# A change to a kernel

A Trainium2 kernel in raw Bass. Each change is traced through the code before it is run; then its result is given, and at the end why.

## The inputs

From the reference program:

~~~python
kernel_name = 'mk_gps_d2_gnn_r32_1842f0'
~~~

The reference program's inputs, by name, type and shape:

~~~text
x: float32 [625, 1024]
src: int32 [10625]
dst: int32 [10625]
edge_weight: float32 [10625]
L0_gnn_W: float32 [1024, 1024]
L0_mix_gamma1: float32 [1024]
L0_mix_beta1: float32 [1024]
L0_mix_wq: float32 [1024, 16, 64]
L0_mix_wk: float32 [1024, 16, 64]
L0_mix_wv: float32 [1024, 16, 64]
L0_mix_wo: float32 [16, 64, 1024]
L0_mix_w1: float32 [1024, 128]
L0_mix_b1: float32 [128]
L0_mix_w2: float32 [128, 1024]
L0_mix_b2: float32 [1024]
L0_ffn_gate_w: float32 [1024, 8]
L0_ffn_gate_up_w: float32 [8, 1024, 128]
L0_ffn_down_w: float32 [8, 64, 1024]
L1_gnn_rms_w: float32 [1024]
L1_gnn_W_down: float32 [1024, 256]
L1_gnn_Wl: float32 [256, 256]
L1_gnn_Wr: float32 [256, 256]
L1_gnn_att: float32 [4, 64]
L1_gnn_W_up: float32 [256, 1024]
L1_mix_Wq: float32 [1024, 1024]
L1_mix_Wk: float32 [1024, 1024]
L1_mix_Wv: float32 [1024, 1024]
L1_mix_Wo: float32 [1024, 1024]
L1_mix_bo: float32 [1024]
L1_mix_proj: float32 [266, 64]
L1_ffn_gate_w: float32 [16, 1024]
L1_ffn_We1: float32 [16, 511, 1024]
L1_ffn_be1: float32 [16, 511]
L1_ffn_We3: float32 [16, 511, 1024]
L1_ffn_be3: float32 [16, 511]
L1_ffn_We2: float32 [16, 1023, 512]
L1_ffn_be2: float32 [16, 1023]
L1_ffn_Ws1: float32 [1023, 1024]
L1_ffn_bs1: float32 [1023]
L1_ffn_Ws3: float32 [1023, 1024]
L1_ffn_bs3: float32 [1023]
L1_ffn_Ws2: float32 [1023, 1024]
L1_ffn_bs2: float32 [1023]
~~~

## The kernel

This version passes the check below. Parts that the changes do not touch are left out, as marked.

~~~python
from contextlib import ExitStack
import concourse.bass as bass
from concourse import mybir
F32 = mybir.dt.float32
BF16 = mybir.dt.bfloat16
F32R = mybir.dt.float32r
F16 = mybir.dt.float16
I32 = mybir.dt.int32
ACT = mybir.ActivationFunctionType
ALU = mybir.AluOpType
AX = mybir.AxisListType
P = 128
N = 625
T = 5
R = N // T
D = 1024
K = D // P
HALF = 512
HEADS, DH = 16, 64
EB = 85
# ... lines 21 to 23 left out
HID = GH * GD
NE0, FF0 = 8, 64
NE1, INTER = 16, 512
SLOTS_W = 6
BLK, SMALL = 128, 64
# ... lines 29 to 33 left out
class Steps:
    def __init__(self, sem):
        self.sem, self.n = sem, 0
    def mark(self, ins, by=1):
# ... lines 38 to 40 left out
class Router:
    def __init__(self, sb, scope, name, ne):
        self.p = sb(name + "_p", [R, T, ne], scope=scope)
        self.left = sb(name + "_left", [R, T, ne], scope=scope)
        self.key = sb(name + "_key", [R, T, ne], scope=scope)
        self.hot = sb(name + "_hot", [R, 2, T, ne], scope=scope)
        self.hit = sb(name + "_hit", [R, T, ne], scope=scope)
        self.w = sb(name + "_w", [R, T, ne], scope=scope)
        self.top = sb(name + "_top", [R, 2, T], scope=scope)
        self.sum = sb(name + "_sum", [R, T], scope=scope)
        self.pick = sb(name + "_pick", [R, T], scope=scope)
        self.rank = sb(name + "_rank", [R, ne], scope=scope)
class Ring:
    def __init__(self, banks, filled, emptied):
        self.banks, self.filled, self.emptied = banks, filled, emptied
        self.made = self.taken = 0
    def produce(self, pe):
        if self.made >= len(self.banks):
            pe.wait_ge(self.emptied, self.made - len(self.banks) + 1)
        self.made += 1
        return self.banks[(self.made - 1) % len(self.banks)]
    def consume(self, eng):
        self.taken += 1
        eng.wait_ge(self.filled, self.taken)
        return self.banks[(self.taken - 1) % len(self.banks)]
    def wait_empty(self, eng):
        if self.made:
            eng.wait_ge(self.emptied, self.made)
class Weights:
    def __init__(self, ring, loaded):
        self.ring, self.loaded = ring, loaded
        self.sources, self.slot_of, self.issued, self.taken, self.freed = [], [], 0, 0, []
    def loads(self, slot, n):
        return self.slot_of[:n].count(slot)
    def issue(self, sp, until=None):
        while self.issued < (len(self.sources) if until is None else until):
            n, src = self.issued, self.sources[self.issued]
            slot = self.slot_of[n]
            if self.loads(slot, n):
                last = max(m for m in range(n) if self.slot_of[m] == slot)
                if last >= len(self.freed):
                    break
                sp.wait_ge(*self.freed[last])
            sp.dma_start(self.ring[:, slot, 0:src.shape[1]], src).then_inc(self.loaded[slot], 16)
            self.issued += 1
    def free(self, sem, value):
        self.freed.append((sem, value))
    def take(self, pe):
        slot = self.slot_of[self.taken]
# ... lines 90 to 95 stand in the diff
    ctx = ExitStack()
    with ctx:
        def sem(name):
            return ctx.enter_context(nc.semaphore(name))
        def sb(name, shape, dt=F32, scope=ctx):
            return scope.enter_context(nc.sbuf_tensor(name, shape, dt))
# ... lines 102 to 115 left out
        wring = sb("wring", [P, SLOTS_W, 4096])
# ... lines 117 to 126 left out
        banks = [ctx.enter_context(nc.psum_tensor(f"bank{i}", [P, HALF], F32)) for i in range(8)]
        d_filled, d_emptied = sem("d_filled"), sem("d_emptied")
        s_filled, s_emptied = sem("s_filled"), sem("s_emptied")
        dring = Ring(banks[0:4], d_filled, d_emptied)
        sring = Ring(banks[4:8], s_filled, s_emptied)
        wt = Weights(wring, [sem(f"weights_in_{i}") for i in range(SLOTS_W)])
# ... lines 133 to 139 left out
        wt.sources = (
            [a["L0_W"][i] for i in range(2)] + [a["L0_wq"][i] for i in range(2)]
            + [a["L0_wk"][i] for i in range(2)] + [a["L0_wv"][i] for i in range(2)]
            + [a["L0_wo"][i] for i in range(2)] + [a["L0_mlp"]]
            + [a["L0_gate_up"][i] for i in range(2)] + [a["L0_down"]]
            + [a["L1_gnn_in"]]
# ... lines 146 to 151 left out
        wt.slot_of = ([0, 1, 2, 3, 0, 1, 2, 3, 2, 3, 0, 2, 3, 4, 5] + [n % 3 for n in range(MIX_LOADS, FFN_LOADS)]
                      + [3])
# ... lines 154 to 202 left out
        def pe_transposes(pe, src, chunks=K):
            for k in range(chunks):
# ... lines 205 to 208 left out
                ins.then_inc(ring.filled, 1)
            for g in range(chunks // 4):
# ... lines 211 to 215 left out
                ins.then_inc(ring.filled, 1)
# ... lines 217 to 230 left out
        def pe_turn(pe, src, t, ready):
            pe.wait_ge(normed.sem, ready)
            for g, ring in ((0, dring), (1, sring)):
# ... lines 234 to 236 left out
                ins.then_inc(ring.filled, 1)
# ... lines 238 to 245 left out
        def keep_turned_norm(eng, ring, parity, i, put):
            bank = ring.consume(eng)
            if i < 4:
                put(ln1_t[:, 2 * i + parity, 0:4 * R], bank[:, 0:4 * R], 2 * i + parity).then_inc(ring.emptied, 1)
# ... lines 250 to 270 left out
        def pe_wait_evacuated(pe):
            dring.wait_empty(pe)
            sring.wait_empty(pe)
        def pe_gemm_rows(pe, act_t, halves=2, chunks=K, beside=None, before=None):
            for h in range(halves):
                w = wt.take(pe)
                for t in range(T):
                    if before:
                        before(h * T + t)
                    bank = dring.produce(pe)
                    for k in range(chunks):
                        ins = pe.matmul(bank[0:R, :], act_t[:, k, tok(t)], w[:, k * HALF:(k + 1) * HALF],
                                        start=(k == 0), stop=(k == chunks - 1))
                    ins.then_inc(d_filled, 1)
                    if t == T - 1:
                        wt.free(dring.filled, dring.made)
                    if beside:
                        beside(h * T + t)
        def pe_gemm_cols(pe, act_t, halves=2, chunks=K, ring=dring, beside=None):
            for h in range(halves):
                w = wt.take(pe)
                for m in range(4):
                    for at, n in TOKEN_PIECES:
                        bank = ring.produce(pe)
                        for k in range(chunks):
                            ins = pe.matmul(bank[:, 0:n], w[:, k * HALF + m * P:k * HALF + (m + 1) * P],
                                            act_t[:, k, at:at + n], start=(k == 0), stop=(k == chunks - 1))
                        ins.then_inc(ring.filled, 1)
                    if beside:
                        beside(h, m)
                wt.free(ring.filled, ring.made)
        def pe_gemm_slot(pe, act_t, chunks):
            w = wt.take(pe)
            for h in range(2):
                for t in range(T):
                    bank = dring.produce(pe)
                    for k in range(chunks):
                        ins = pe.matmul(bank[0:R, :], act_t[:, k, tok(t)],
                                        w[:, k * D + h * HALF:k * D + (h + 1) * HALF],
# ... lines 310 to 315 stand in the diff
                    yield t, slice(h * HALF, (h + 1) * HALF), dring.consume(v)[0:R, :]
        def cols_tiles(eng, halves=2, ring=dring):
            for m in range(4 * halves):
                for at, n in TOKEN_PIECES:
                    yield m, slice(at, at + n), ring.consume(eng)[:, 0:n]
# ... lines 321 to 327 left out
        def as_turned(flat):
            return flat[:, 0:K * N].rearrange("p (k n) -> p k n", n=N)
        def as_rows(flat):
            return flat[0:R, 0:T * D].rearrange("r (t d) -> r t d", d=D)
        ln1_t = turned_a
        l0 = scope()
        CH_B = 5
        CHUNKS, CHUNK = EB // CH_B, CH_B * R
        eq_buf = sb("eq_buf", [P, CHUNK + D], scope=l0)
        eq, eq_part = eq_buf[0:R, 0:CHUNK], eq_buf[0:R, CHUNK:2 * CHUNK]
        bcast = eq_buf[0:R, CHUNK:CHUNK + D]
# ... lines 339 to 342 left out
        zeros = eq_buf[:, 0:HALF]
        upper = wring[:, 4:6, :].rearrange("p s c -> p (s c)")
        upper_at = [0]
        def above(floats, rows=R):
            upper_at[0] += floats
            return upper[0:rows, upper_at[0] - floats:upper_at[0]]
        support = above(T * D).rearrange("r (t d) -> r t d", d=D)
        rows_b = above(4 * CHUNK, P).rearrange("p (s k c) -> p s k c", s=2, k=2)
# ... lines 351 to 353 left out
        edge_sums = above(2 * EB).rearrange("r (b k) -> r b k", k=2)
        edge_at = above(EB).bitcast(I32)
        spare_row = above(1, P)
        spare_f = above(1)
# ... lines 358 to 364 stand in the diff
        tokens_in = [sem(f"tokens_in_{t}") for t in range(T)]
        x_in = tokens_in
        ints_in, ids_made, ids_out = sem("ints_in"), Steps(sem("ids_made")), sem("ids_out")
        tables_clear, rows_in = sem("tables_clear"), [sem("rows_in_0"), sem("rows_in_1")]
        chunk_made, dd = sem("chunk_made"), Steps(sem("dd"))
        added = [sem("added_0"), sem("added_1")]
        pairs_in = [sem("pairs_in_0"), sem("pairs_in_1")]
        pairs_summed, pairs_out, adj_turned = sem("pairs_summed"), sem("pairs_out"), sem("adj_turned")
# ... lines 373 to 378 stand in the diff
        vplus = flat_d[0:R, :].rearrange("r (t h d) -> r t h d", t=T, h=HEADS)
        l0.close()
        STAB = 0.001
# ... lines 382 to 387 stand in the diff
            @block.tensor
            def _(pe):
                pe.wait_ge(pool_step.sem, 1)
                pe_keep_busy(pe, 46)
# ... lines 392 to 399 left out
                def turn_norm(n):
                    if n == TURN_NORM_AT:
                        pe.wait_ge(normed.sem, 2 * T)
                    if TURN_NORM_AT <= n < TURN_NORM_AT + 5:
                        i = n - TURN_NORM_AT
                        for parity, ring in ((0, dring), (1, sring)):
                            bank = ring.produce(pe)
                            for j in range(4):
                                t, k = (j, 2 * i + parity) if i < 4 else (4, 4 * parity + j)
                                ins = pe.transpose(bank[:, tok(j)], ln1[:, t, k * P:(k + 1) * P], ident[0:R, 0:R])
                            ins.then_inc(ring.filled, 1)
                def beside(n):
                    turn_next(n)
                    turn_norm(n)
                pe_gemm_rows(pe, xn_t, before=wait_tile, beside=beside)
                pe.wait_ge(d_emptied, dring.made - 1)
# ... lines 416 to 425 stand in the diff
                    for t in range(T):
                        ins = pe.matmul(bank[:, 0:PAIR], kp[:, t, p * P:(p + 1) * P],
                                        vplus[:, t, 2 * p:2 * p + 2, :].rearrange("r h d -> r (h d)"),
                                        start=(t == 0), stop=(t == T - 1))
                    ins.then_inc(d_filled, 1)
                pe_wait_evacuated(pe)
                for t in range(T):
                    for p0, n in GROUPS:
                        bank = dring.produce(pe)
                        for p in range(p0, p0 + n):
                            ins = pe.matmul(bank[0:R, (p - p0) * PAIR:(p - p0 + 1) * PAIR], q_t[:, p, tok(t)],
                                            kvs[:, p, :], start=True, stop=True)
                        ins.then_inc(d_filled, 1)
                pe_wait_evacuated(pe)
                pe_transposes(pe, kp)
                pe_wait_evacuated(pe)
                def turn_adjacency(n):
# ... lines 443 to 446 left out
                    weights = pairs[:, t % 2, 0, :].rearrange("r (n k) -> r n k", k=2)[:, :, 0]
# ... lines 448 to 456 left out
            def _(pool):
# ... lines 458 to 468 left out
                for b in range(EB):
                    if b % CH_B == 0:
                        pool.wait_ge(chunk_made, b // CH_B + 1)
                    if b == 12 * CH_B:
                        pool.wait_ge(d_filled, marks["s1_read"][0] + 1)
                        pool.memset(vplus[:, :, :, DH:DH + 1], 1.0).then_inc(mix_set, 1)
                    if b == (CHUNKS - 1) * CH_B:
                        pool.memset(kvs, 0.0).then_inc(mix_set, 1)
# ... lines 477 to 481 left out
                def load_pairs(t):
                    for k in range(2):
                        pool.dma_start(pairs[:, t % 2, k, :],
                                       tables_d[k][0:N * N, :].rearrange("(d s) k -> d (s k)", s=N)[tok(t), :])\
                            .then_inc(pairs_in[t % 2], 16)
# ... lines 487 to 491 left out
                for t in range(T):
                    pool.wait_ge(pairs_in[t % 2], 32 * (t // 2 + 1))
# ... lines 494 to 496 left out
                    pool.dma_start(pairs_d[tok(t), :], pairs[:, t % 2, 0, :]).then_inc(pairs_out, 16)
# ... lines 498 to 501 left out
            def dve_ids(v):
                def step(ins):
                    ids_made.mark(ins)
                    after(v, ids_made)
                v.wait_ge(ints_in, 64)
# ... lines 507 to 519 left out
            def dve_chunk(v, c):
# ... lines 521 to 524 left out
                v.wait_ge(rows_in[c % 2], 32 * (c // 2 + 1))
# ... lines 526 to 545 left out
            def _(v):
                def copy(o, i):
                    return v.tensor_copy(o, i)
# ... lines 549 to 565 left out
                for n in range(2 * T):
                    t, cols = n % T, slice(n // T * HALF, (n // T + 1) * HALF)
                    v.tensor_copy(support[:, t, cols], dring.consume(v)[0:R, :]).then_inc(d_emptied, 1)
                    if n + 2 < T:
                        keep_turned_rows(v, dring, 0, xn_t, n + 2, copy)
# ... lines 571 to 587 left out
                        dve_chunk(v, n - 2)
                for n, (m, cols, bank) in enumerate(cols_tiles(v)):
                    v.tensor_scalar(q_t[:, m, cols], bank, 0.0, STAB, ALU.max, ALU.add).then_inc(d_emptied, 1)
                    if n == 0:
# ... lines 592 to 604 stand in the diff
                    v.tensor_copy(kvs[0:DH, p, 0:DH + 1], bank[0:DH, 0:DH + 1])
                    v.tensor_copy(kvs[DH:P, p, DH + 1:PAIR], bank[DH:P, DH + 1:PAIR]).then_inc(d_emptied, 1)
                for t in range(T):
                    for p0, n in GROUPS:
# ... lines 609 to 612 left out
                        v.tensor_tensor(kp[:, t, hs.start * DH:hs.stop * DH].rearrange("r (h d) -> r h d", d=DH),
                                        bank[:, :, 0:DH], den[:, hs].unsqueeze(2).to_broadcast([R, 2 * n, DH]),
                                        ALU.mult).then_inc(d_emptied, 1)
                evac_transposes(v, dring, 0, ln1_t, lambda o, i, k: v.tensor_copy(o, i))
                def keep_adjacency(n):
# ... lines 618 to 620 left out
                    v.tensor_copy(adj_t[:, 0:4, tok(t)], dring.consume(v)[0:R, 0:4 * R].rearrange("r (s n) -> r s n", n=R))\
                        .then_inc(d_emptied, 1)
                    v.tensor_copy(adj_t[:, 4, tok(t)], dring.consume(v)[0:R, 0:R]).then_inc(d_emptied, 1)
                dve_add_to_res(v, beside=keep_adjacency)
            @block.scalar
            def _(s):
                def load_rows(c):
                    for k, row in enumerate((pid_d, a["edge_w"])):
                        s.dma_start(rows_b[:, c % 2, k, :], row[:, c * CHUNK:(c + 1) * CHUNK].to_broadcast([P, CHUNK]))\
                            .then_inc(rows_in[c % 2], 16)
# ... lines 631 to 634 left out
                s.dma_start(ints[0:EB, 0:R], a["src_rows"]).then_inc(ints_in, 16)
                s.dma_start(ints[0:EB, P:P + R], a["dst_rows"]).then_inc(ints_in, 16)
                s.dma_start(ints[0:R, 2 * P:2 * P + EB], a["src"]).then_inc(ints_in, 16)
                s.dma_start(ints[0:R, 3 * P:3 * P + EB], a["dst"]).then_inc(ints_in, 16)
                def copy(o, i):
                    return s.activation(o, i, ACT.Copy)
                for t in range(T):
                    act_tile_root(s, t)
                    if t == 1:
                        for kept in range(2):
                            keep_turned_rows(s, sring, 1, xn_t, kept, copy)
                    if t == 2:
                        s.wait_ge(ids_made.sem, 4)
                        s.dma_start(pid_d.rearrange("o (b e) -> (o b) e", e=R), floats[0:EB, 0:R]).then_inc(ids_out, 16)
                for t in range(2, T):
                    keep_turned_rows(s, sring, 1, xn_t, t, copy)
                    if t == 2:
                        s.wait_ge(ids_out, 16)
                        load_rows(0)
                        load_rows(1)
                        act_ln_root(s)
                s.wait_ge(consts_in, 32)
                for i in range(5):
                    next_rows((2 + i,))
# ... lines 659 to 664 stand in the diff
                for t in range(T):
                    for r0, n in ((0, 112), (112, R - 112)):
                        sp.dma_start(support[r0:r0 + n, t, :], a["x"][t * R + r0:t * R + r0 + n, :]).then_inc(x_in[t], 16)
                    if t == 1:
                        wt.issue(sp, until=1)
# ... lines 670 to 675 left out
                wt.issue(sp, until=10)
                sp.wait_ge(pairs_out, 16 * T)
                sp.wait_ge(adj_turned, T)
                wt.issue(sp, until=13)
        mid_t = eq_buf[:, 0:N]
# ... lines 681 to 693 left out
        def spare(name, shape, scope=None):
# ... lines 695 to 698 left out
            flat = wring[0:shape[0], 5, spare_at[0] - size:spare_at[0]]
# ... lines 700 to 704 left out
        x_t, rows = turned_a, as_rows(flat_c)
# ... lines 706 to 726 left out
        def pe_turn_logits(pe, made, bank, flat):
            pe.wait_ge(d_emptied, made)
            for t in range(0, T, 2):
                rows = P if t < T - 1 else SMALL
# ... lines 731 to 733 left out
        def dve_keep_logits(v, flat):
            bank = dring.consume(v)
            for odd in range(2):
                rows, n = slice(odd * SMALL, (odd + 1) * SMALL), (T + 1 - odd) // 2 * R
                ins = v.tensor_copy(flat[rows, 0:n], bank[rows, 0:n])
            ins.then_inc(d_emptied, 1)
        def dve_top2(v, r, ne, call):
            def step(ins):
                dve_step.mark(ins)
                after(v, dve_step)
# ... lines 744 to 747 left out
            v.tensor_tensor(r.p[:], bank, per_row(r.top[:, 0, :]), ALU.subtract).then_inc(d_emptied, 1)
# ... lines 749 to 754 left out
            left = r.p
            for n in range(2):
# ... lines 757 to 761 left out
                if n == 0:
                    step(v.scalar_tensor_tensor(out=r.left[:], in0=r.hot[:, 0, :, :], scalar=-4.0, in1=r.p[:],
                                                op0=ALU.mult, op1=ALU.add))
                    left = r.left
# ... lines 766 to 789 left out
        def carve(floats, rows=R):
# ... lines 791 to 808 left out
        sums = context_flat[:, 0:N]
# ... lines 810 to 833 left out
        def logits_of(v, first):
# ... lines 835 to 841 left out
            v.tensor_reduce(
                logit[:, first:first + GB, :].rearrange("r b h -> r (b h)"),
                lrelu.rearrange("r b (h d) -> r (b h) d", d=GD), AX.X, ALU.add).then_inc(logits_made, 1)
# ... lines 845 to 882 left out
        counts = [flat[:, 0:2 * N].rearrange("r (n k) -> r n k", k=2) for flat in (lrelu_flat, wring[0:R, 2, 2048:])]
# ... lines 884 to 901 left out
        negs_made, ratio_set, features_set = sem("negs_made"), sem("ratio_set"), sem("features_set")
        CH = ((0, MC), (MC, MC), (2 * MC, M - 2 * MC))
        RATIO, EPS_F = float(M) ** -0.5, 1e-4
        UNITS, Q_LAG = HEADS * T, T
# ... lines 906 to 913 stand in the diff
        WEIGH_AT = {2: 0, 3: 1, 5: 2, 6: 3, 7: 4}
        UP_AT = {6: 0, 7: 1, 8: 2, 9: 3}
        def add_up(v, t):
            after(v, dve_step)
# ... lines 918 to 927 left out
        with nc.Block() as block:
            @block.tensor
            def _(pe):
                def agg_tile(n):
                    h, t = agg_order[n]
                    bank = dring.produce(pe)
                    for s in range(T):
                        ins = pe.matmul(bank[0:R, :], adj_t[:, s, tok(t)], support[:, s, h * HALF:(h + 1) * HALF],
# ... lines 936 to 941 left out
                pe_wait_evacuated(pe)
# ... lines 943 to 1029 left out
                def ends(h, m):
# ... lines 1031 to 1033 left out
                    for t in range(T):
                        bank = dring.produce(pe)
                        for side in range(2):
                            for k in range(2):
                                at = K * HID + side * 2 * HID + k * HID
# ... lines 1039 to 1101 left out
                pe_wait_evacuated(pe)
                for u in range(UNITS + Q_LAG + 3):
# ... lines 1104 to 1117 left out
                    if 0 <= k < UNITS:
# ... lines 1119 to 1122 left out
                        at = (t * HEADS + h) * (DH + 1)
                        for c, (m0, m) in enumerate(CH):
                            ins = pe.matmul(banks[4 + h % 2][0:m, c * WIDE:(c + 1) * WIDE], kf[:, k % 2, m0:m0 + m],
                                            v1_flat[:, at:at + WIDE], start=(t == 0 and c == 0), stop=(t == T - 1),
                                            skip_group_check=True)
                        ins.then_inc(hsem["k_used"], 1)
                    q = u - Q_LAG - 3
                    if 0 <= q < UNITS:
# ... lines 1131 to 1136 left out
                        at = t * (DH + 1)
                        for c, (m0, m) in enumerate(CH):
                            ins = pe.matmul(banks[6 + h % 2][0:R, at:at + 2 * (DH + 1)], qf_t[0:m, q % 2, c, :],
                                            context[0:m, h % 2, c, :], start=(c == 0), stop=(c == 2),
                                            skip_group_check=True)
# ... lines 1142 to 1156 left out
                pe_wait_evacuated(pe)
# ... lines 1158 to 1180 left out
                def up_product(t):
                    if t == 0:
                        up.append(wt.take(pe))
                    pe.wait_ge(s_emptied, gat_marks["rows", t])
# ... lines 1185 to 1202 left out
            def _(pool):
                pool_rank(pool, router, NE0, rank_made)
                pool.memset(no_edge[:], NO_EDGE).then_inc(fills_set, 1)
                for t in range(T):
                    pool.wait_ge(normed.sem, LN_MLP + t + 1)
                    pool.dma_start(res[:, t, :], a["x"][tok(t), :], accum_op=ALU.add).then_inc(x_added[t], 16)
# ... lines 1209 to 1228 left out
            def _(v):
# ... lines 1230 to 1238 left out
                def copy(o, i):
                    return v.tensor_copy(o, i)
# ... lines 1241 to 1252 left out
                for kind, n in tile_order:
# ... lines 1254 to 1261 left out
                    v.tensor_tensor(kp[:, n % T, half], bank, bcast[:, half], ALU.add).then_inc(d_emptied, 1)
# ... lines 1263 to 1324 left out
                for n, (at, cols) in enumerate(TOKEN_PIECES):
                    if n == 1:
                        keep_turned_rows(v, dring, 0, x1_t, T - 1, copy)
                    for m in range(2):
                        bank = dring.consume(v)
                        v.tensor_copy(down_t[:, m, at:at + cols], bank[:, 0:cols]).then_inc(d_emptied, 1)
# ... lines 1331 to 1361 left out
                def keep_sums(side):
                    v.wait_ge(squares_used, 4 * side + 4)
                    for n, (at, cols) in enumerate(TOKEN_PIECES):
                        v.tensor_copy(sums[:, at:at + cols], banks[SUMS_BANK[side] + n][:, 0:cols]).then_inc(sums_kept, 1)
# ... lines 1366 to 1374 left out
                for n in range(2 * T):
                    t, cols = n % T, slice(n // T * HALF, (n // T + 1) * HALF)
                    if n == 2 * T - 1:
                        bank = dring.consume(v)[0:R, 0:HEADS]
                        v.tensor_tensor(neg_k[:], neg_k[:], bank.unsqueeze(1).to_broadcast([R, T, HEADS]),
                                        ALU.subtract).then_inc(d_emptied, 1)
                        v.wait_ge(d_emptied, dring.taken)
                        v.sem_inc(negs_made, 1)
                    h0 = cols.start // DH
                    v.tensor_copy(v1[:, t, h0:h0 + HALF // DH, 0:DH],
                                  dring.consume(v)[0:R, :].rearrange("r (h d) -> r h d", d=DH)).then_inc(d_emptied, 1)
                    if n < KMAX_TILES:
                        for u in range(n * KMAX_U, (n + 1) * KMAX_U):
                            product = dring.consume(v)
                            h, t_key = kmax_unit(u)
                            v.tensor_reduce(kmax[:, t_key, h:h + 1], product[0:R, 0:M], AX.X, ALU.max)\
# ... lines 1391 to 1395 left out
                    if n == KMAX_TILES - 1:
                        keep_sums(1)
                        v.wait_ge(d_emptied, dring.taken)
                        v.tensor_reduce(hmax[:], kmax[:].rearrange("r t h -> r h t"), AX.X, ALU.max).then_inc(maxima_made, 1)
                    if n == KMAX_TILES:
                        bank = dring.consume(v)
                        dve_step.mark(v.tensor_reduce(gmax[:], bank[0:HEADS, 0:R], AX.X, ALU.max))
# ... lines 1403 to 1405 left out
                            .then_inc(maxima_made, 1)
                        keep_negs(neg_q)
                    if n in V_GROUP_AT:
                        for _ in edge_logits(v, V_GROUP_AT[n]):
# ... lines 1410 to 1416 stand in the diff
                        pair = top[:, t, h - 1:h + 1]
                        v.tensor_scalar(pair, pair, -1.0, None, ALU.mult).then_inc(tops_made, 1)
                def find_tops(t):
# ... lines 1420 to 1424 left out
                for u in range(UNITS + Q_LAG + 4):
                    q = u - Q_LAG
                    if 0 <= q < UNITS:
                        h, t = q // T, q % T
                        v.wait_ge(hsem["q_prod"], q + 1)
                        dve_step.mark(v.tensor_reduce(q_top[:, q % 2, 0:1], banks[1 + q % 2][0:R, 0:M], AX.X, ALU.max))
                        after(v, dve_step)
                        v.tensor_tensor(q_top[:, q % 2, 1:2], neg_q[:, t, h:h + 1], q_top[:, q % 2, 0:1],
                                        ALU.subtract).then_inc(hsem["q_top_made"], 1)
                    q = u - Q_LAG - 3
                    if 0 <= q < UNITS and q % T == T - 1:
                        h = q // T
                        v.wait_ge(hsem["q_used"], q + 1)
                        rows_o = banks[6 + h % 2][0:R, 0:T * (DH + 1)].rearrange("r (t d) -> r t d", d=DH + 1)
# ... lines 1439 to 1444 left out
                    if 0 <= k < UNITS and k % T == T - 1:
# ... lines 1446 to 1449 left out
                        for c, (m0, m) in enumerate(CH):
                            ins = v.tensor_copy(context[0:m, h % 2, c, 0:DH + 1],
                                                banks[4 + h % 2][0:m, c * WIDE:c * WIDE + DH + 1])
                        ins.then_inc(hsem["ctx_copied"], 1)
                    if u in LATE_STEP_AT:
                        next(late, None)
                for _ in late:
                    pass
# ... lines 1458 to 1464 stand in the diff
                    for h in range(GH):
                        if h % 2 == 0:
                            v.wait_ge(exps_made, 2 * t + h // 2 + 1)
                        soft.mark(v.tensor_tensor_reduce(probs[:, t % 2, h, :], probs[:, t % 2, h, :],
# ... lines 1469 to 1474 left out
                for n, (t, cols, bank) in enumerate(rows_tiles(v)):
# ... lines 1476 to 1491 left out
            def _(s):
# ... lines 1493 to 1501 left out
                def copy(o, i):
                    return s.activation(o, i, ACT.Copy)
# ... lines 1504 to 1519 left out
                def keep_hidden(t):
                    s.activation(x_t[:, 0:4, tok(t)], sring.consume(s)[:, 0:4 * R].rearrange("p (k r) -> p k r", k=4),
                                 ACT.Copy).then_inc(s_emptied, 1)
# ... lines 1523 to 1542 left out
                for buf in (q1_t, k1_t):
                    for m, cols, bank in cols_tiles(s, ring=sring):
                        s.activation(buf[:, m, cols], bank, ACT.Copy, scale=DN).then_inc(s_emptied, 1)
# ... lines 1546 to 1590 left out
                def keep_turned(t):
                    for a in range(T):
                        s.activation(probs_t[:, t % 2, a, :, :], sring.consume(s)[0:R, 0:GH * R]
                                     .rearrange("r (h d) -> r h d", h=GH), ACT.Copy).then_inc(s_emptied, 1)
                def keep_rows(t):
                    s.activation(gat_t[:, :, tok(t)], sring.consume(s)[:, 0:2 * R].rearrange("p (k r) -> p k r", k=2),
                                 ACT.Copy).then_inc(s_emptied, 1)
# ... lines 1598 to 1621 left out
            def _(sp):
# ... lines 1623 to 1636 left out
                for r0, n in ((0, 112), (112, R - 112)):
                    for table, at in ((xl_d, 0), (xr_d, HID)):
                        sp.dma_start(table.rearrange("(t p) d -> p t d", p=R)[r0:r0 + n],
                                     xlr[r0:r0 + n, :, at:at + HID]).then_inc(scratch_out, 16)
# ... lines 1641 to 1647 left out
                def load_split(to, rows, done):
                    for r0, n in ((0, 112), (112, R - 112)):
                        sp.dma_start(to[r0:r0 + n], rows[r0:r0 + n]).then_inc(done, 16)
# ... lines 1651 to 1693 left out
        def turn_big(pe, first=bank_ta, second=bank_tb):
            for bank, k0, filled in ((first, 0, ta_filled), (second, 4, tb_filled)):
# ... lines 1696 to 1698 left out
                ins.then_inc(filled, 1)
# ... lines 1700 to 1711 left out
        def gather(pool, to, index, done):
            pool.indirect_dma_start(out=to[:], out_offset=None, in_=xn3_d,
                                    in_offset=bass.IndirectOffsetOnAxis(ap=index, axis=0)).then_inc(done, 16)
# ... lines 1715 to 1720 left out
        earlier = sb("earlier", [P, P], scope=s12)
        before = sb("before", [R, T + 1, NE1], scope=s12)
# ... lines 1723 to 1745 left out
        def load_expert(sp, expert, m, slot):
            sp.dma_start(wring[:, slot, :], expert_rows[bass.ds(expert * 3 + m, 1), :, :]
                         .rearrange("m p c -> (m p) c")).then_inc(wt.loaded[slot], 16)
        with nc.Block() as block:
            @block.tensor
            def _(pe):
                def count_hits():
                    pe.wait_ge(hits_made, 1)
                    bank = dring.produce(pe)
                    flat = "r t e -> r (t e)"
# ... lines 1756 to 1788 left out
            def _(v):
                def step(ins):
                    dve_step.mark(ins)
                    after(v, dve_step)
                def per_row(x):
                    return x.unsqueeze(2).to_broadcast([R, T, NE1])
                def copy(o, i):
                    return v.tensor_copy(o, i)
# ... lines 1797 to 1904 left out
                v.tensor_reduce(upper_half[:], ident[:, SMALL:], AX.X, ALU.add).then_inc(places_made, 1)
# ... lines 1906 to 1912 left out
            def _(s):
                def copy(o, i):
                    return s.activation(o, i, ACT.Copy)
# ... lines 1916 to 2020 left out
        slots = wring[0:R].rearrange("p s c -> p (s c)")
# ... lines 2022 to 2025 left out
        mixed, summed = picks[:, 0], picks[:, 1]
# ... lines 2027 to 2031 left out
        S, TIMES, WT, DOT, E, ROOT, INV, A, Y0, C, TMP, HALVES, S3, T3, INNER, LAST = (
            slice(0, 2), slice(2, 4), slice(4, 6), 6, 7, 8, 9, 10, 11, slice(12, 14), 14, slice(15, 17), 17, 18, 19,
            20)
# ... lines 2035 to 2056 left out
        with nc.Block() as block:
# ... lines 2058 to 2076 left out
            def _(pe):
                pe_wait_evacuated(pe)
                def weights(slot, i):
                    pe.wait_ge(wt.loaded[slot], 16 * i + 16 * (SLOT_LOADS[slot] + 1))
# ... lines 2081 to 2122 left out
                def first_block():
                    pe.wait_ge(small_picked, 1)
                    small_product(weights(4, -1), 0)
                    small_product(weights(5, -1), 1).then_inc(gu_filled, 1)
# ... lines 2127 to 2137 left out
                def routed(i, first):
# ... lines 2139 to 2154 left out
                    small_product(weights(4, i), 1).then_inc(gu_filled, 1)
# ... lines 2156 to 2196 left out
            def _(v):
                def small_hidden(k):
                    v.wait_ge(biases_spread, 2 * k + 1)
                    v.wait_ge(gu_filled, k + 1)
                    for half in range(2):
                        rows = slice(half * SMALL, (half + 1) * SMALL)
# ... lines 2203 to 2214 left out
                def small_rows_out(k):
                    v.wait_ge(os_filled, k + 1)
                    for half in range(2):
                        rows = slice(half * SMALL, (half + 1) * SMALL)
                        at = 2 * INTER + half * HALF
# ... lines 2220 to 2261 left out
                def step(ins):
                    tail.mark(ins)
                    after(v, tail)
# ... lines 2265 to 2302 left out
                def finish(t, cols):
# ... lines 2304 to 2307 left out
                t1, t2 = (small[:, TIMES.start + n, :] for n in range(2))
# ... lines 2309 to 2347 left out
                whole, left, right = slice(0, D), slice(0, HALF), slice(HALF, D)
# ... lines 2349 to 2376 left out
                last = slice(4, 5)
# ... lines 2378 to 2385 left out
                v.scalar_tensor_tensor(out=res[:, 4, right], in0=tail_banks[5][0:R, :], scalar=small[:, INV, last],
                                       in1=res[:, 4, right], op0=ALU.mult, op1=ALU.add).then_inc(res_done, 1)
# ... lines 2388 to 2533 left out
            def _(sp):
# ... lines 2535 to 2561 left out
                sp.dma_start(wring[:, 0, :], a["L1_Ws2"][0]).then_inc(wt.loaded[0], 16)
                sp.wait_ge(u_filled, turns * 2)
                sp.dma_start(wring[:, 1, :], a["L1_Ws2"][1]).then_inc(wt.loaded[1], 16)
# ... lines 2565 to 2588 left out
def arrays_of(x, src, dst, edge_weight, **w):
# ... lines 2590 to 2626 left out
    slots = [e.reshape(NE1, -1, P, e.shape[2]).transpose(0, 2, 1, 3).reshape(NE1, P, 4096) for e in (e1, e3, e2)]
# ... lines 2628 to 2645 left out
~~~

## The check

Each version is built for the chip and then run in the instruction-level simulator with its race detector on. The run must end, and the outputs must be finite and agree with the reference within bounds. A version can fail by a data race, a semaphore race, a deadlock, NaN or inf, wrong values, a read of memory that it has not written, or a refusal by the build. The simulator fills memory that was never written with NaN and refuses most reads of bytes that still belong to an earlier tile. The race detector takes semaphore waits and drains, with what follows from them, as order. Queue order serves between TensorE's matmuls and transposes, except in the row-tile case below; on another engine it does not order a compute instruction's write after an earlier compute instruction's read, whatever the distance. It also counts as data races, when nothing orders them, two engines on one PSUM bank and 32-partition quadrant, reads included; two matmuls from different row tiles of one tiling mode into one bank and quadrant; and two Pool instructions in which different Q7 cores both read or both write the same 16 partitions, the cores being counted from each operand's start partition. A wait on an engine's compute instruction covers its earlier compute instructions. Most reads of SBUF or PSUM bytes last written under another tensor's name are refused, padding included.

## Change 1, to the kernel above

~~~diff
--- before.py
+++ after.py
@@ -90,6 +90,21 @@
         pe.wait_ge(self.loaded[slot], 16 * (self.loads(slot, self.taken) + 1))
         self.taken += 1
         return self.ring[:, slot, :]
+class Seven:
+    FILLS = ("last_left", "p1_0", "p1_1", "last_right", "p2_0", "p2_1", "p7_0", "p7_1", "p6_0", "p6_1",
+             "p4_0", "p4_1", "p5_0", "p5_1", "p3_0", "p3_1")
+    STEPS = ("s3", "s1_early", "s2", "t3", "t2", "t4", "s1", "u2_0", "u3_0", "u2_1", "u3_1", "t1", "s4",
+             "c21_0", "c21_1", "c22_0", "c22_1", "c12_0", "c12_1")
+    COPIES = ("c_left", "p1_0", "p1_1", "c_right", "c11_0", "c11_1")
+    def __init__(self, n, filled, stepped, copied):
+        self.filled, self.stepped, self.copied = filled, stepped, copied
+        self.fill_from, self.step_from, self.copy_from = (n * len(x) for x in (self.FILLS, self.STEPS, self.COPIES))
+    def copy(self, name):
+        return self.copy_from + self.COPIES.index(name) + 1
+    def fill(self, name):
+        return self.fill_from + self.FILLS.index(name) + 1
+    def step(self, name):
+        return self.step_from + self.STEPS.index(name) + 1
 def tok(t):
     return slice(t * R, (t + 1) * R)
 def gps_kernel(nc, a, out):
@@ -310,6 +325,99 @@
                                         start=(k == 0), stop=(k == chunks - 1))
                     ins.then_inc(d_filled, 1)
             wt.free(dring.filled, dring.made)
+        seven_sems = sem("seven_filled"), sem("seven_stepped"), sem("seven_copied")
+        X, W, Y, Z = (4, 5), (0, 1), (6, 7), (2, 3)
+        def pe_gemm_seven(pe, x, f, sums, before=None):
+            left = wt.take(pe)
+            def tile(bank, at, weights, k0, done, start=True):
+                for k in range(4):
+                    ins = pe.matmul(banks[bank][0:R, :], at(k), weights[:, (k0 + k) * HALF:(k0 + k + 1) * HALF],
+                                    start=start and k == 0, stop=k == 3, skip_group_check=not start)
+                if done:
+                    ins.then_inc(f.filled, 1)
+            def rows(k0, t):
+                return lambda k: x[:, k0 + k, tok(t)]
+            def summed(n, p):
+                return lambda k: sums[n][:, k, tok(p)]
+            def until(name):
+                pe.wait_ge(f.stepped, f.step(name))
+            def last(bank, weights):
+                for k in range(K):
+                    ins = pe.matmul(banks[bank][0:R, :], x[:, k, tok(T - 1)], weights[:, k * HALF:(k + 1) * HALF],
+                                    start=(k == 0), stop=(k == K - 1))
+                ins.then_inc(f.filled, 1)
+            last(Y[1], left)
+            if before:
+                pe.wait_ge(before.copied, before.copy("c11_1"))
+            for p in range(2):
+                tile(X[p], rows(0, p), left, 0, True)
+            right = wt.take(pe)
+            last(Y[0], right)
+            for p in range(2):
+                pe.wait_ge(f.copied, f.copy(f"p1_{p}"))
+                tile(X[p], rows(4, p), left, 4, True, start=False)
+            until("t3")
+            if before:
+                pe.wait_ge(before.stepped, before.step("c12_1"))
+            else:
+                dring.wait_empty(pe)
+            for p in range(2):
+                tile(Z[p], summed(0, p), right, 0, True)
+            until("t2")
+            pe.wait_ge(f.copied, f.copy("c_right"))
+            for p in range(2):
+                tile(Y[p], summed(1, p), left, 0, True)
+            until("t4")
+            for p in range(2):
+                until(f"u3_{p}")
+                tile(Z[p], rows(4, 2 + p), left, 4, True, start=False)
+            until("t1")
+            for p in range(2):
+                tile(W[p], summed(0, p), left, 0, True)
+            wt.free(f.filled, f.fill("p5_1"))
+            until("s4")
+            for p in range(2):
+                until(f"c22_{p}")
+                tile(W[p], summed(1, p), right, 4, True, start=False)
+            wt.free(f.filled, f.fill("p3_1"))
+        def act_gemm_seven(s, f, place, shaped):
+            for name, fill, bank, t, h in (
+                    ("c_left", "last_left", Y[1], T - 1, 0), ("p1_0", "p1_0", X[0], 0, 1), ("p1_1", "p1_1", X[1], 1, 1),
+                    ("c_right", "last_right", Y[0], T - 1, 1), ("c11_0", "p2_0", X[0], 0, 0),
+                    ("c11_1", "p2_1", X[1], 1, 0)):
+                s.wait_ge(f.filled, f.fill(fill))
+                s.activation(place(t, h), shaped(banks[bank][0:R, :]), ACT.Copy).then_inc(f.copied, 1)
+        def dve_gemm_seven(v, x, f, sums, slots, place, shaped, finish=None):
+            a11, a12 = x[:, 0:4, 0:2 * R], x[:, 4:8, 0:2 * R]
+            a21, a22 = x[:, 0:4, 2 * R:4 * R], x[:, 4:8, 2 * R:4 * R]
+            b11, b21, b12, b22 = (wring[:, slot, k0 * HALF:(k0 + 4) * HALF] for slot in slots for k0 in (0, 4))
+            def step(name, out, in0, in1, op=ALU.add, fill=None, after_step=None):
+                if fill:
+                    v.wait_ge(f.filled, f.fill(fill))
+                if after_step:
+                    v.wait_ge(f.stepped, f.step(after_step))
+                v.tensor_tensor(out, in0, in1, op).then_inc(f.stepped, 1)
+            def bank(n):
+                return shaped(banks[n][0:R, :])
+            step("s3", sums[0], a11, a21, ALU.subtract)
+            step("s1_early", sums[1], a21, a22)
+            step("s2", sums[1], sums[1], a11, ALU.subtract, after_step="s1_early")
+            step("t3", b12, b22, b12, ALU.subtract, fill="last_right")
+            step("t2", b11, b12, b11, after_step="t3")
+            step("t4", b21, b21, b11, ALU.subtract, fill="p2_1", after_step="t2")
+            step("s1", sums[0], a21, a22, fill="p7_1")
+            for p in range(2):
+                v.wait_ge(f.copied, f.copy(f"p1_{p}"))
+                step(f"u2_{p}", place(p, 1), bank(Y[p]), place(p, 1), fill=f"p6_{p}")
+                step(f"u3_{p}", place(2 + p, 1), bank(Z[p]), place(p, 1), after_step=f"u2_{p}")
+            step("t1", b11, b22, b11, ALU.subtract, fill="p6_1", after_step="t4")
+            step("s4", sums[1], a12, sums[1], ALU.subtract, after_step="s2")
+            for p in range(2):
+                step(f"c21_{p}", place(2 + p, 0), bank(Z[p]), place(p, 1), fill=f"p4_{p}", after_step=f"u2_{p}")
+            for p in range(2):
+                step(f"c22_{p}", place(2 + p, 1), bank(W[p]), place(2 + p, 1), fill=f"p5_{p}", after_step=f"u3_{p}")
+            for p in range(2):
+                step(f"c12_{p}", place(p, 1), bank(W[p]), place(p, 1), fill=f"p3_{p}", after_step=f"u2_{p}")
         def rows_tiles(v, halves=2):
             for h in range(halves):
                 for t in range(T):
@@ -358,7 +466,11 @@
         seen = above(CH_B)
         sel = above(CH_B)
         assert upper_at[0] <= 2 * 4096
-        kvs = rows_b.rearrange("p s k c -> p (s k c)")[:, 0:K * 2 * (DH + 1)].rearrange("p (k d) -> p k d", k=K)
+        KVS = K * 2 * (DH + 1)
+        kvs = rows_b.rearrange("p s k c -> p (s k c)")[:, 0:KVS].rearrange("p (k d) -> p k d", k=K)
+        pair_sums = [flat.rearrange("p (k n) -> p k n", k=4) for flat in (
+            eq_buf[:, 0:4 * 2 * R], rows_b.rearrange("p s k c -> p (s k c)")[:, KVS:KVS + 4 * 2 * R])]
+        keys_seven, values_seven = (Seven(n, *seven_sems) for n in range(2))
         lower = wring[:, 0:2, :].rearrange("p s c -> p (s c)")
         pairs = lower[0:R, 0:8 * N].rearrange("r (s k c) -> r s k c", s=2, k=2)
         adj_t = lower[0:R, 8 * N:13 * N].rearrange("r (s n) -> r s n", n=N)
@@ -373,6 +485,7 @@
         mix_set, MIX_ONES, MIX_KVS = sem("mix_set"), 1, 2
         fills_set, FILL_ZEROS, FILL_NO_EDGE = sem("fills_set"), 1, 2
         spare_set = sem("spare_set")
+        keys_clipped = sem("keys_clipped")
         xn_t, ln1 = as_turned(flat_b), as_rows(flat_c)
         ints, floats = flat_d[:, 0:4 * P].bitcast(I32), flat_d[:, 4 * P:8 * P]
         q_t, kp = as_turned(flat_b), as_rows(flat_c)
@@ -382,6 +495,12 @@
         PAIR = 2 * (DH + 1)
         GROUPS = ((0, 3), (3, 3), (6, 2))
         marks = {}
+        def key_rows(t, h):
+            return kp[:, t, h * HALF:(h + 1) * HALF]
+        def value_rows(t, h):
+            return vplus[:, t, h * HALF // DH:(h + 1) * HALF // DH, 0:DH]
+        def by_head(rows):
+            return rows.rearrange("r (h d) -> r h d", d=DH)
         TURN_AT, EARLY_CHUNKS = 3, 8
         TURN_NORM_AT = 4
         with nc.Block() as block:
@@ -416,10 +535,12 @@
                 sring.wait_empty(pe)
                 marks["s1_read"] = (dring.made, sring.made)
                 pe_gemm_cols(pe, ln1_t)
-                pe_gemm_rows(pe, ln1_t)
+                pe_gemm_seven(pe, ln1_t, keys_seven, pair_sums)
                 marks["keys_done"] = wt.freed[5]
-                pe_gemm_rows(pe, ln1_t)
-                pe_wait_evacuated(pe)
+                pe_gemm_seven(pe, ln1_t, values_seven, pair_sums, before=keys_seven)
+                pe.wait_ge(values_seven.stepped, values_seven.step("c12_1"))
+                pe.wait_ge(values_seven.copied, values_seven.copy("c11_1"))
+                pe.wait_ge(keys_clipped, T)
                 pe.wait_ge(mix_set, MIX_KVS)
                 for p in range(K):
                     bank = dring.produce(pe)
@@ -592,13 +713,12 @@
                         dve_chunk(v, EARLY_CHUNKS)
                     if n % 2:
                         dve_chunk(v, EARLY_CHUNKS + 1 + n // 2)
-                for t, cols, bank in rows_tiles(v):
-                    v.tensor_scalar(kp[:, t, cols], bank, 0.0, STAB, ALU.max, ALU.add).then_inc(d_emptied, 1)
-                v.wait_ge(mix_set, MIX_ONES)
-                for t, cols, bank in rows_tiles(v):
-                    h0 = cols.start // DH
-                    v.tensor_copy(vplus[:, t, h0:h0 + HALF // DH, 0:DH],
-                                  bank.rearrange("r (h d) -> r h d", d=DH)).then_inc(d_emptied, 1)
+                dve_gemm_seven(v, ln1_t, keys_seven, pair_sums, (0, 1), key_rows, lambda bank: bank)
+                v.wait_ge(keys_seven.copied, keys_seven.copy("c11_1"))
+                v.wait_ge(keys_seven.stepped, keys_seven.step("c12_1"))
+                for t in range(T):
+                    v.tensor_scalar(kp[:, t, :], kp[:, t, :], 0.0, STAB, ALU.max, ALU.add).then_inc(keys_clipped, 1)
+                dve_gemm_seven(v, ln1_t, values_seven, pair_sums, (2, 3), value_rows, by_head)
                 v.wait_ge(mix_set, MIX_KVS)
                 for p in range(K):
                     bank = dring.consume(v)
@@ -659,6 +779,9 @@
                     keep_turned_norm(s, sring, 1, i, lambda o, i, k: s.activation(
                         o, i, ACT.Identity, scale=gb[:, 0, k:k + 1], bias=gb[:, 1, k:k + 1]))
                 next_rows(range(7, CHUNKS))
+                act_gemm_seven(s, keys_seven, key_rows, lambda bank: bank)
+                s.wait_ge(mix_set, MIX_ONES)
+                act_gemm_seven(s, values_seven, value_rows, by_head)
                 evac_transposes(s, sring, 1, ln1_t, lambda o, i, k: s.activation(o, i, ACT.Copy))
             @block.sync
             def _(sp):
@@ -906,8 +1029,9 @@
         hs_names = ("k_prod", "k_exp", "k_feat", "k_used", "q_prod", "q_top_made", "q_exp", "q_turned",
                     "q_feat", "q_used", "ctx_copied", "o_copied")
         hsem = {n: sem(n) for n in hs_names}
-        score_in = [sem("score_in_0"), sem("score_in_1")]
-        count_in = [sem("count_in_0"), sem("count_in_1")]
+        score_in, count_in = rows_in, [ints_in, ids_out]
+        SCORES_FROM = [32 * len(range(n, CHUNKS, 2)) for n in range(2)]
+        COUNTS_FROM = [64, 16]
         TURN_AT = {4: 0, 5: 1, 6: 2, 7: 3, 8: 4}
         ROWS_AT = {5: 0, 6: 1, 7: 2, 8: 3, 9: 4}
         FIND_AT = {1: 0, 2: 1, 4: 2, 5: 3, 6: 4}
@@ -1410,7 +1534,7 @@
                             pass
                 def find_top(t, h):
                     if h == 0:
-                        v.wait_ge(score_in[t % 2], 32 * (t // 2 + 1))
+                        v.wait_ge(score_in[t % 2], SCORES_FROM[t % 2] + 32 * (t // 2 + 1))
                     soft.mark(v.tensor_reduce(top[:, t, h:h + 1], scores[:, t % 2, :, h], AX.X, ALU.max))
                     if h % 2:
                         after(v, soft)
@@ -1458,7 +1582,7 @@
                 v.wait_ge(hsem["o_copied"], HEADS)
                 evac_transposes(v, dring, 0, k1_t, lambda o, i, k: v.tensor_copy(o, i))
                 def weigh(t):
-                    v.wait_ge(count_in[t % 2], 32 * (t // 2 + 1))
+                    v.wait_ge(count_in[t % 2], COUNTS_FROM[t % 2] + 32 * (t // 2 + 1))
                     soft.mark(v.tensor_tensor(counts[t % 2][:, tok(t), 1], counts[t % 2][:, tok(t), 1],
                                               ident[0:R, 0:R], ALU.add))
                     after(v, soft)
~~~

### Trace

1. Hunks in order.
   - `Seven` numbers 16 fills, 19 steps and 6 copies.
   - `pe_/act_/dve_gemm_seven` use banks 4-7 (X, Y) and 0-3 (W, Z), weight slots 0,1 then 2,3, and three new semaphores.
   - `pair_sums` is placed in `eq_buf[:, 0:1000]` and `rows_b` floats 1040 to 2039.
   - `keys_clipped` and the row helpers are added.
   - The PE key and value products are replaced and a `pe_wait_evacuated` is removed.
   - DVE evacuation is replaced and ACT evacuation is added.
   - `score_in` and `count_in` become `rows_in` and `ints_in`/`ids_out`, with offsets in two waits.

2. Do the name tables match issue order? PE issues last_left, p1_0, p1_1, last_right, p2, p7, p6, p4, p5, p3, which equals `FILLS`. DVE issues s3, s1_early, s2, t3, t2, t4, s1, u2_0, u3_0, u2_1, u3_1, t1, s4, c21, c22, c12, which equals `STEPS`. The ACT tuple equals `COPIES`. For values, n=1 gives bases 16, 19 and 6, the totals the keys leave behind.

3. Is the algebra right? `b11,b21` come from the left slot and `b12,b22` from the right. T3=B22-B12, T2=T3+B11, T4=B21-T2, and T1=B22-T2=B12-B11. S3=A11-A21, S2=A21+A22-A11, S1=A21+A22, S4=A12-S2. U2=P1+P6 and U3=U2+P7. Bank Z holds P7+P4 with P4=A22·T4, so c21=U2+P7+P4 is C21. c22=U3+P5. W then accumulates P3=S4·B22, and c12=U2+P5+P3. X accumulates P1+P2 as C11. Ten (t,h) places are written: six by ACT copies, with (0,1) and (1,1) finished by DVE, and four by DVE alone. The values are correct.

4. Are weights overwritten while PE still reads them? t3 waits on `fill="last_right"` (4), which follows last_left and p1, so both b12 and the b11 that t2 writes are free. t4 waits for p2_1, the last raw B21 read. t1 waits for p6_1 and step t4, covering both PE and DVE reads of T2. B22 is never altered. PE loads are awaited in `take`, and DVE inherits that through last_right.

5. Are the sums safe? s1 overwrites S3 only after p7_1. s4 overwrites S2 after t1's p6_1 wait and with `after_step="s2"`. p7 follows t3 (after s3), p6 follows t2 (after s2), p5 follows t1 (after s1), and p3 follows s4. Values' s3 and s1_early come after DVE waited for keys' c12_1, whose fill p3_1 means every PE read of the sums ended.

6. PSUM banks, keys. `sring.wait_empty(pe)` precedes use of banks 4-7. p2_p waits for the copy of p1_p. p6 on banks 6,7 waits for c_right, and c_left is earlier on ACT. p7 on 2,3 waits for `dring.wait_empty`, which also frees W. p4_p waits for u3_p, the DVE reader of Z[p]; p3_p waits for c22_p, the reader of W[p]. No foreign start falls in a bank between its start and its `start=False` continuation. The Trainium skill's PSUM page says a matmul without first_mm adds where the bit is set, and the starting tile covered the same columns and quadrants.

7. PSUM banks, values. The first write is bank 7 before any `before` wait: does DVE still read it? u2_1 read bank 7, and keys' PE already waited for u3_1, a later step. Bank 6 is covered likewise. X waits for keys' c11_1. Z and W wait for keys' c12_1.

8. Deadlock? PE issues last_left, p1 and last_right with no DVE wait beyond q tiles already being consumed. ACT reaches its copies after `next_rows(range(7, CHUNKS))`, which depends on chunks that DVE runs between q tiles already produced. DVE t3 needs last_right; PE p7 needs t3; s1 needs p7_1; u2_0 needs p6_0, and p6 needs t2 and c_right. t4 precedes s1 on DVE, so PE passes t4. u3_0 and u3_1 do not need p4. t1 needs p6_1; c21 needs p4; c22 needs p5; p3 needs c22. No cycle appears.

9. DVE write-after-read hazards on place(p,1). u3_p and c21_p read it, and c12_p writes it with only `after_step=u2_p`. The fill p3_p follows PE's wait on c22_p, which follows c21_1 in count, and DVE waits for that fill. This is ordered. place(2+p,1), written by u3 and rewritten by c22, carries `after_step=u3_p`.

10. The clip waits for copied c11_1 and step c12_1, so all of `kp` is final; PE waits for `keys_clipped, T`. The kp alias of `ln1` is read by PE transposes earlier than last_left, so ACT's wait covers it. In values, `s.wait_ge(mix_set, MIX_ONES)` moves to ACT; DVE's first write to vplus waits for copied p1_0, issued after it. PE keeps MIX_KVS.

11. The removed `pe_wait_evacuated` is replaced by waits on values c12_1 and c11_1. Ring counters are untouched by the new products, so `dring.produce` finds its condition met. Later ACT overwrites of `ln1_t` come after PE passed c12_1, so DVE's reads of A blocks ended.

12. Freeing. `wt.freed[5]` is keys' p3_1, a (sem, value) pair as before; after it neither PE nor DVE touches the key weights in slots 0,1. `wo` into slots 2 and 3 waits for values p5_1 and p3_1. At p5 the left slot has no DVE access left, since t1 came before it; t1 is also the last DVE read of the right slot.

13. Reused semaphores. Chunks 0 to 16 give nine even and eight odd loads, 288 and 256, equal to `SCORES_FROM`. `ints_in` has four loads, 64; `ids_out` one, 16. Each is fully awaited in the first block (DVE on rows_in and ints_in, ACT on ids_out) and the new increments fall in the next block. Four names replace four, so the count is level.

14. Space and shapes. 1000 fits in eq_buf's 1649; 1040+1000 fits in rows_b's 2500 and is disjoint from `kvs`. Operands are [P,4,250], [P,2048], [R,512] or [R,8,64]; each tensor_tensor has at most one PSUM input.

15. First write of `eq_buf` by s3: could the last chunk's reads of `eq` still be open? The last q tile, n=15, runs `dve_chunk` 16, and s3 has no wait of its own. Chunk 16 ends in lines 526 to 545, which are left out; `dd` is a Steps counter for DVE steps there, and the small `seen`/`sel` buffers suggest a tail after the eq reads, but that is not printed. The load time of `bcast`, overlapping floats 625 to 999, is also unprinted. Neither gives a visible failure.

16. Weighing: the printed waits close the arithmetic, banks, weights and rings. The riskiest new access is s3's write over eq_buf after the last chunk, for which no printed line closes the hazard; next is c12's overwrite, closed by `until(f"c22_{p}")`. No fault was found, so a pass is forecast with doubt on step 15.

Verdict before the run: it passes the check (chance of passing: 72 in 100).

### Result

The version passed the check. It also gave the right result on a Trainium2 chip.

## Why change 1 passed

A near version failed with a data race:

~~~text
PsumBankConflict: PSUM bank conflict (core 0): PE WRITE(bank4) and the earlier Activation READ(bank4) both use PSUM bank 4, partitions 0-31, and nothing orders them: the earlier instruction is Activation instruction #63 and engine PE is only synchronized with Activation instructions through #62.
Prior Instruction I-2145 : ACT Activation wait:S[seven_filled]>=5 out=[dt.float32@flat_c_set:[[5120, 125], [1, 512]]] in=[dt.float32@bank4_set:[[512, 125], [1, 512]], 0, 1, 0] func=ActivationFunctionType.Copy  update:S[seven_copied]++1
[cut]
~~~

From that version to this one (the hunks that bear on the fault; one other is left out):

~~~diff
--- before.py
+++ after.py
@@ -328,5 +328,5 @@
         seven_sems = sem("seven_filled"), sem("seven_stepped"), sem("seven_copied")
         X, W, Y, Z = (4, 5), (0, 1), (6, 7), (2, 3)
-        def pe_gemm_seven(pe, x, f, sums, free_banks):
+        def pe_gemm_seven(pe, x, f, sums, before=None):
             left = wt.take(pe)
             def tile(bank, at, weights, k0, done, start=True):
@@ -348,13 +348,18 @@
                 ins.then_inc(f.filled, 1)
             last(Y[1], left)
+            if before:
+                pe.wait_ge(before.copied, before.copy("c11_1"))
             for p in range(2):
                 tile(X[p], rows(0, p), left, 0, True)
             right = wt.take(pe)
             last(Y[0], right)
-            free_banks()
             for p in range(2):
                 pe.wait_ge(f.copied, f.copy(f"p1_{p}"))
                 tile(X[p], rows(4, p), left, 4, True, start=False)
             until("t3")
+            if before:
+                pe.wait_ge(before.stepped, before.step("c12_1"))
+            else:
+                dring.wait_empty(pe)
             for p in range(2):
                 tile(Z[p], summed(0, p), right, 0, True)
@@ -531,8 +536,7 @@
                 marks["s1_read"] = (dring.made, sring.made)
                 pe_gemm_cols(pe, ln1_t)
-                pe_gemm_seven(pe, ln1_t, keys_seven, pair_sums, lambda: dring.wait_empty(pe))
+                pe_gemm_seven(pe, ln1_t, keys_seven, pair_sums)
                 marks["keys_done"] = wt.freed[5]
-                pe_gemm_seven(pe, ln1_t, values_seven, pair_sums,
-                              lambda: pe.wait_ge(keys_seven.stepped, keys_seven.step("c12_1")))
+                pe_gemm_seven(pe, ln1_t, values_seven, pair_sums, before=keys_seven)
                 pe.wait_ge(values_seven.stepped, values_seven.step("c12_1"))
                 pe.wait_ge(values_seven.copied, values_seven.copy("c11_1"))
~~~

The easiest place to break is the hand-over of banks 4 and 5 from the key product to the value product. ACT's last two key copies, `"c11_0"` and `"c11_1"`, read X. No later step of the key product waits for them: PE's highest copy wait is `f.copy("c_right")`, 4, and DVE's are `f.copy(f"p1_{p}")`, 2 and 3. The values' p1 tiles then start in X. `pe.wait_ge(before.copied, before.copy("c11_1"))`, value 6, stands before those tiles and orders them.

The near version lacked that line. Its `free_banks` for the values waited only on `keys_seven.stepped`, and only after the p1 tiles and `last(Y[0], right)`. The message names the ACT read of bank4 that waits for `seven_filled` >= 5, the keys' p2_0, so the read is `"c11_0"`. PE was synchronized only through the ACT instruction before it, likely the `"c_right"` copy. The PE write is likely the values' p1_0.

The deciding rule is the check's: two engines on one PSUM bank and quadrant need an order. The Trainium skill's PSUM page agrees that a TensorE write against a ScalarE read there raises a collision.

Z and W wait for the keys' `step("c12_1")`, and bank 7 is covered by the earlier `until("u3_1")`.

The trace in hindsight. Step 7 decided it: "X waits for keys' c11_1" is the line whose absence raced in the near version. Recounted: 16 fills, 19 steps, 6 copies; `freed[5]` is the keys' second slot; rows_in totals are 9 × 32 = 288 and 8 × 32 = 256; four semaphores replace four. Step 15 rested on left-out lines 526 to 545. The pass shows that the simulator saw no race from the `eq_buf` write; the printed code still does not show the ordering line. That step did not ask the same of `sums[1]`, floats 1040 to 2039 of `rows_b`, where chunk 16's rows occupy floats 0 to 1249; the passing run reports no race there either.

To carry over. When a routine that writes fixed PSUM banks is called twice in a row, list the last reader of each bank on every engine in the first call, and check that the writing engine is ordered after that reader before the second call's first write of the bank, here by a wait on that engine's own counter in either call. A wait on the other evacuating engine's counter covers the bank only if the reader's completion follows from what that engine had waited for, directly or through another engine's waits.
